# A change to a kernel

A Trainium2 kernel in raw Bass. Each change is traced through the code before it is run; then its result is given, and at the end why.

## The inputs

From the reference program:

~~~python
kernel_name = 'mk_hybrid_d1_jaxref_r8_0b7c15'
~~~

The reference program's inputs, by name, type and shape:

~~~text
L0_attn_a_hidden_states: float32 [8, 512, 128]
L0_attn_a_Wq: float32 [128, 1024]
L0_attn_a_Wk: float32 [128, 1024]
L0_attn_a_Wv: float32 [128, 1024]
L0_attn_a_Wo: float32 [1024, 128]
L0_attn_a_rel_bias_table: float32 [32, 16]
L0_attn_b_Wq: float32 [128, 128]
L0_attn_b_bq: float32 [128]
L0_attn_b_Wk: float32 [128, 128]
L0_attn_b_bk: float32 [128]
L0_attn_b_Wv: float32 [128, 128]
L0_attn_b_bv: float32 [128]
L0_attn_b_dist_emb: float32 [255, 8]
L0_attn_b_Wo: float32 [128, 128]
L0_attn_b_bo: float32 [128]
L0_attn_b_ln_gamma: float32 [128]
L0_attn_b_ln_beta: float32 [128]
L0_ffn_wqkv: float32 [2, 128, 1536]
L0_ffn_q_scale: float32 [2, 64]
L0_ffn_k_scale: float32 [2, 64]
L0_ffn_wo: float32 [2, 512, 128]
L0_ffn_ln_g: float32 [2, 128]
L0_ffn_ln_b: float32 [2, 128]
L0_ffn_w1: float32 [2, 128, 682]
L0_ffn_b1: float32 [2, 682]
L0_ffn_w2: float32 [2, 341, 128]
L0_ffn_b2: float32 [2, 128]
~~~

## The kernel

This version passes the check below. Parts that the changes do not touch are left out, as marked.

~~~python
from contextlib import ExitStack
import numpy as np
import concourse.bass as bass
from concourse import mybir
ALU = mybir.AluOpType
ACT = mybir.ActivationFunctionType
AX = mybir.AxisListType
F32 = mybir.dt.float32
I32 = mybir.dt.int32
P = 128
BATCH, SEQ, DIM = 8, 512, 128
LT = SEQ // P
NT = BATCH * LT
# ... lines 14 to 17 left out
BUCKETS = 32
TABLE_W = SEQ + (LT - 1) * P
DIST_W = 2 * SEQ
HF, DF = 8, 64
INNER = HF * DF
PAIRS_F = HF // 2
WINDOW = 64
KEYS = P + WINDOW
HID = 341
CHUNKS = [(0, 128), (128, 128), (256, HID - 256)]
# ... lines 28 to 30 left out
LN_EPS = 1e-5
L2_EPS = 1e-24
HB, DB = 16, 8
DIST_B = 255
SPLIT_ORDER = ([0, 0, 1, 1, 0, 2], [0, 1, 0, 1, 2, 0])
# ... lines 36 to 46 left out
def program(nc, arg):
    stack = ExitStack()
    phase = ExitStack()
    def sem(name):
        return stack.enter_context(nc.semaphore(name))
# ... lines 52 to 57 left out
    def starting(name, n):
        s = sem(name)
        START[s] = n
        return s
# ... lines 62 to 65 left out
    ident = keep("ident", [P, P])
    ps = stack.enter_context(nc.psum_tensor("ps", [P, 8, 512], F32))
    x_loaded, out_stored = sem("x_loaded"), sem("out_stored")
    ident_ready, phase_done = sem("ident_ready"), sem("phase_done")
    residual_added, gate = sem("residual_added"), sem("gate")
# ... lines 71 to 80 left out
    RSQRT_STEPS = 10
# ... lines 82 to 86 left out
    def rsqrt(dve, out, v, t, step, at):
        nc.vector.tensor_scalar(out.bitcast(I32), v.bitcast(I32), -0.5, 1597463007.0,
                                ALU.mult, ALU.add).then_inc(step, 1)
        for k in range(3):
            dve.wait_ge(step, at + 1 + 3 * k)
            nc.vector.tensor_tensor(t[0], out, out, ALU.mult).then_inc(step, 1)
            dve.wait_ge(step, at + 2 + 3 * k)
            nc.vector.scalar_tensor_tensor(t[1], t[0], -0.5, v, ALU.mult, ALU.mult).then_inc(step, 1)
            dve.wait_ge(step, at + 3 + 3 * k)
            nc.vector.scalar_tensor_tensor(out, t[1], 1.5, out, ALU.add, ALU.mult).then_inc(step, 1)
        dve.wait_ge(step, at + RSQRT_STEPS)
    def vector_ln(dve, k, kt=None, src=None, eps=LN_EPS):
        src = xs if src is None else src
        with dve.Fori(0, BATCH // 2) as bb:
            for q in range(2):
# ... lines 102 to 113 left out
                at = i * (RSQRT_STEPS + 1)
# ... lines 115 to 145 left out
    def sb(name, shape, dt=F32):
        return phase.enter_context(nc.sbuf_tensor(name, shape, dt))
# ... lines 148 to 226 left out
    def tensor_attn_a(pe):
# ... lines 228 to 261 left out
        def mix_values(u, par, lt):
# ... lines 263 to 273 left out
        def row_scales(u, par, busy):
# ... lines 275 to 327 left out
    def scalar_attn_a(act):
# ... lines 329 to 349 left out
        def step(s, par, first, last):
            if not last:
                move_q(s + 1, 1 - par)
            for a in range(8):
# ... lines 354 to 359 left out
                if a % 2 == 1:
                    out, src, place, use = moved_probs(s, a)
                    place.wait_full(act, use)
                    nc.scalar.activation(out, src, ACT.Copy).then_inc(place.emptied, 1)
# ... lines 364 to 370 left out
    def vector_attn_a(dve):
# ... lines 372 to 374 left out
        def bias_and_min(u, par, a):
# ... lines 376 to 381 left out
            dve.sem_inc(gate, 1)
            z = TABLE_W - SEQ - lt * P
            nc.vector.tensor_tensor_reduce(out=a_s[:, r, :], in0=ps[:, h, :], in1=a_table[:, par, h, z:z + SEQ],
                                           scale=1.0, scalar=BIG, op0=ALU.add, op1=ALU.min,
# ... lines 386 to 389 left out
        def move_out(u, par):
# ... lines 391 to 393 left out
            nc.vector.tensor_tensor(a_oT[:, :], ps[:, 4 + par, :], a_scale[:, :], ALU.mult).then_inc(a_oT_moved, 1)
        def add_to_x(u):
            dve.wait_ge(a_out_full, u + 1)
            dve.wait_ge(a_x_added, u + 1)
            rows = xs[:, bass.ts(u // PAIRS_A, LT), :].rearrange("p t d -> p (t d)")
            nc.vector.tensor_tensor(rows, rows, ps[:, QV_BANK, :], ALU.add).then_inc(a_x_added, 1)
        def step(s, par, first, last):
            if not last:
                move_k(s + 1, 1 - par)
            for a in range(8):
                if a < 7:
                    bias_and_min(s, par, a + 1)
                elif not last:
                    bias_and_min(s + 1, 1 - par, 0)
                if a % 2 == 0:
                    out, src, place, use = moved_probs(s, a)
                    place.wait_full(dve, use)
                    nc.vector.tensor_copy(out, src).then_inc(place.emptied, 1)
# ... lines 412 to 427 left out
    f_wqkv = sb("f_wqkv", [P, 3 * INNER])
    f_wo = sb("f_wo", [P, PAIRS_F, DIM])
    f_w1 = sb("f_w1", [P, 2 * HID])
    f_w2 = sb("f_w2", [P, 3, DIM])
    f_ln = sb("f_ln", [P, 2])
    f_b1 = sb("f_b1", [P, 2, 3])
    f_b2 = sb("f_b2", [P, DIM])
    f_gain = sb("f_gain", [P, 2, DF])
    f_angle = sb("f_angle", [P, 2, LT, 2, DF])
    f_cs = sb("f_cs", [P, 2, LT, 2, DF])
    f_mask = sb("f_mask", [P, 2, KEYS])
# ... lines 439 to 447 stand in the diff
    f_qk = sb("f_qk", [P, 2 * INNER])
    f_qT = sb("f_qT", [P, 2, PAIRS_F, P])
    f_kT = sb("f_kT", [P, PAIRS_F, WINDOW + SEQ])
    f_v = sb("f_v", [P, 2, INNER])
    f_vb = sb("f_vb", [P, 2, INNER])
    f_s = sb("f_s", [P, 2, 2, KEYS])
    f_min = sb("f_min", [P, 2, 2])
    f_p = sb("f_p", [P, 2, 2, KEYS])
    f_sum = sb("f_sum", [P, 2, HF])
    f_rsum = sb("f_rsum", [P, 2, HF])
    f_pT = sb("f_pT", [P, 2, 4, P])
    f_scale = sb("f_scale", [P, SEQ])
    f_oT = sb("f_oT", [P, SEQ])
# ... lines 461 to 469 stand in the diff
    f_hid = sb("f_hid", [P, 3, P])
# ... lines 471 to 515 stand in the diff
            before(l, layer)
            ffn_layer(eng, layer, step)
            if after is not None:
                after(layer)
            barrier(eng, layer + F_BARRIER[call])
    def sync_ffn_const(sp):
        sp.dma_start(f_angle[:, 0, :, :, :], arg["rotary"][0]).then_inc(f_const_loaded, 16)
        sp.dma_start(f_angle[:, 1, :, :, :], arg["rotary"][1]).then_inc(f_const_loaded, 16)
        sp.dma_start(f_mask[:, :, :], arg["window_mask"]).then_inc(f_const_loaded, 16)
    def sync_ffn(sp, call):
# ... lines 526 to 532 stand in the diff
            sp.dma_start(f_wo[:, :, :], arg["L0_ffn_wo"][l].rearrange("(c p) n -> p c n", p=P)).then_inc(done, 16)
            sp.dma_start(f_w1[:, :], arg["L0_ffn_w1"][l]).then_inc(done, 16)
            for c, (at, w) in enumerate(CHUNKS):
                sp.dma_start(f_w2[0:w, c, :], arg["L0_ffn_w2"][l, at:at + w, :]).then_inc(done, 16)
                for half in range(2):
                    sp.dma_start(f_b1[0:w, half, c:c + 1],
                                 arg["L0_ffn_b1"][l, half * HID + at:half * HID + at + w].unsqueeze(1)).then_inc(done, 16)
            sp.dma_start(f_ln[:, 0:1], arg["L0_ffn_ln_g"][l].unsqueeze(1)).then_inc(done, 16)
            sp.dma_start(f_ln[:, 1:2], arg["L0_ffn_ln_b"][l].unsqueeze(1)).then_inc(done, 16)
            sp.dma_start(f_b2[:, :], arg["L0_ffn_b2"][l].unsqueeze(0).broadcast_to([P, DIM])).then_inc(done, 16)
# ... lines 543 to 549 stand in the diff
            hold(sp, f_pv, a.g * 4 + 4)
            sp.dma_start(f_vb[0:WINDOW, 1 - a.par, :], f_v[WINDOW:P, a.par, :]).then_inc(f_vb_loaded[1 - a.par], 16)
        def after(layer):
            for q in range(2):
                hold(sp, f_vb_loaded[q], (layer + 1) * (8 * NT) + 16)
# ... lines 555 to 563 stand in the diff
            for h in range(2):
                swap = slice((1 - h) * 32, (1 - h) * 32 + 32)
                nc.gpsimd.tensor_tensor(f_cs[:, 0, :, :, h * 32:h * 32 + 32], f_angle[:, 0, :, :, h * 32:h * 32 + 32],
                                        f_gain[:, :, h * 32:h * 32 + 32].unsqueeze(1).broadcast_to([P, LT, 2, 32]),
                                        ALU.mult).then_inc(f_tabled, 1)
# ... lines 569 to 583 stand in the diff
                nc.gpsimd.tensor_tensor(f_rot[:, :], f_rc[:, :], f_rs[:, :], ALU.add).then_inc(f_rotated, 1)
                pool.wait_ge(f_rotated, a.g + 2)
                pool.wait_ge(f_rn_ready, a.g + 1)
# ... lines 587 to 606 stand in the diff
            r = i % 2
            pe.wait_ge(f_exped, b.g * 8 + 2 * i + 6)
            pe.wait_ge(f_pT_moved, b.g * 4 + i + 1)
            for h in range(2):
                nc.tensor.transpose(ps[:, 4, h * P:(h + 1) * P], f_p[:, r, h, WINDOW:KEYS], ident[:, :])
                last = nc.tensor.transpose(ps[0:WINDOW, 4, (2 + h) * P:(3 + h) * P], f_p[:, r, h, 0:WINDOW], ident[:, :])
            last.then_inc(f_pT_full, 1)
        def mix_values(b, i):
            if i == 0:
                pe.wait_ge(f_v_moved, b.g + 1)
                pe.wait_ge(f_vb_loaded[b.par], b.g * 8 + (16 if b.par == 0 else 24))
                pe.wait_ge(f_oT_moved, b.g + 1)
            pe.wait_ge(f_pT_moved, b.g * 4 + i + 2)
            for n, vals in enumerate((f_v, f_vb)):
                for h in range(2):
                    c = (2 * i + h) * DF
# ... lines 623 to 718 stand in the diff
                act.wait_ge(f_inverted, b.g + 1)
            act.wait_ge(f_pT_full, b.g * 4 + i + 1)
            for h in range(2):
# ... lines 722 to 747 stand in the diff
                if a.par == 0:
                    act.wait_ge(f_vb_loaded[1], a.g * 8 + 16)
                else:
                    act.wait_ge(f_vb_loaded[0], a.g * 8 + 8)
                copy(f_v[:, a.par, :], ps[:, V, :], f_v_moved)
            if b is not None:
                exps(b, 1)
                move_probs(b, 1)
# ... lines 756 to 788 stand in the diff
            dve.wait_ge(f_scored, b.g * 4 + i + 1)
# ... lines 790 to 796 stand in the diff
        def move_probs(b, i):
            dve.wait_ge(f_pT_full, b.g * 4 + i + 3)
# ... lines 799 to 864 stand in the diff
                nc.vector.tensor_copy(f_kT[:, :, WINDOW + a.lt * P:WINDOW + (a.lt + 1) * P],
                                      ps[:, 1, :].rearrange("p (i l) -> p i l", l=P)).then_inc(f_kT_moved, 1)
# ... lines 867 to 879 stand in the diff
    UNITS_B = BATCH * HB // QB
    STACK = 6 * DB
    WIN = SEQ + P
    EW = 2 * SEQ
    BF16 = mybir.dt.bfloat16
    split_dram = nc.dram_tensor("split_qk", [BATCH, 2, 3, P, SEQ], BF16).ap()
    stack_dram = nc.dram_tensor("stack_qk", [UNITS_B, 2, STACK, QB, SEQ], BF16).ap()
    rel_dram = [nc.dram_tensor("rel_q", [BATCH, LT, HB, P, WIN], F32).ap(),
                nc.dram_tensor("rel_k", [BATCH, LT, HB, P, WIN], F32).ap()]
    b_v_all = sb("b_v_all", [P, NT, DIM])
    b_wo = sb("b_wo", [P, HB // QB, DIM])
# ... lines 891 to 900 left out
    b_w = sbs("b_w", [P, 3, DIM])
    b_col = sbs("b_col", [P, 2])
    b_colq = sbs("b_colq", [P, 1])
    b_bv = sbs("b_bv", [P, DIM])
    b_bo = sbs("b_bo", [P, DIM])
# ... lines 906 to 916 left out
    def sync_b_prep(sp):
        done = b_const_loaded
        sp.wait_ge(b_pads, 2)
        for n in range(2):
            for c in range(2):
                sp.dma_start(b_onehot[:, n, c, :], arg["emb_onehot"][n, c * P:(c + 1) * P, :]).then_inc(done, 16)
        for g in range(6):
            sp.dma_start(b_emb[:, 0, g, :], arg["L0_attn_b_dist_emb"][0:P, :]).then_inc(done, 16)
            sp.dma_start(b_emb[0:DIST_B - P, 1, g, :], arg["L0_attn_b_dist_emb"][P:DIST_B, :]).then_inc(done, 16)
        sp.dma_start(b_pick[:, :, :], arg["stack_pick"]).then_inc(done, 16)
        for n, w in enumerate(("L0_attn_b_Wq", "L0_attn_b_Wk", "L0_attn_b_Wv")):
            sp.dma_start(b_w[:, n, :], arg[w]).then_inc(done, 16)
        for n, w in enumerate(("L0_attn_b_bq", "L0_attn_b_bk")):
            sp.dma_start(b_col[:, n:n + 1], arg[w].unsqueeze(1)).then_inc(done, 16)
        sp.dma_start(b_bv[:, :], arg["L0_attn_b_bv"].unsqueeze(0).broadcast_to([P, DIM])).then_inc(done, 16)
        sp.dma_start(b_bo[:, :], arg["L0_attn_b_bo"].unsqueeze(0).broadcast_to([P, DIM])).then_inc(done, 16)
        for h in range(QB):
            sp.dma_start(b_wo[32 * h:32 * h + DB, :, :],
                         arg["L0_attn_b_Wo"].rearrange("(q h c) n -> h c q n", h=QB, c=DB)[h]).then_inc(done, 16)
# ... lines 936 to 939 left out
    def tensor_b_prep(pe):
        pe.wait_ge(b_const_loaded, 16 * B_CONST)
        for n in range(2):
            for half in range(2):
                for c in range(2):
                    last = nc.tensor.matmul(ps[0:STACK, 2 * n + half, :], b_emb[:, c, :, :].rearrange("p g c -> p (g c)"),
                                            b_onehot[:, n, c, half * 512:(half + 1) * 512], start=(c == 0), stop=(c == 1))
            last.then_inc(b_e_full, 1)
    def vector_b_prep(dve):
# ... lines 949 to 956 left out
        for n in range(2):
# ... lines 958 to 965 left out
            for k in (1, 2):
                out = b_e[:, n, :] if k == 2 else b_e32[:, 1, :]
                src = b_e32[:, 0, :] if k == 1 else b_e32[:, 1, :]
# ... lines 969 to 973 left out
    def sync_b0(sp):
        def step(b, q, i):
            hold(sp, b_v_moved, b + 1)
            sp.dma_start(b_in[:, q, :], b_yT[:, bass.ts(b, SEQ)]).then_inc(b_in_loaded[q], 16)
            hold(sp, b_split, b * 3 + 9)
            for n in range(2):
                sp.dma_start(split_dram[b, n].rearrange("s p t -> p s t"),
                             b_spl[:, q, :, n * SEQ:(n + 1) * SEQ]).then_inc(b_split_stored[q], 16)
# ... lines 982 to 986 left out
        def step(b, q, i):
            pe.wait_ge(b_in_loaded[q], i * 16 + 16)
            pe.wait_ge(b_qk_moved, b * 2 + 2)
            pe.wait_ge(b_v_moved, b + 1)
            for n in range(2):
                nc.tensor.matmul(ps[:, 4 * q + n, :], b_w[:, n, :], b_in[:, q, :], start=True, stop=True)
            for rt in range(LT):
                last = nc.tensor.matmul(ps[:, 4 * q + 2, rt * P:(rt + 1) * P], b_in[:, q, rt * P:(rt + 1) * P],
                                        b_w[:, 2, :], start=True, stop=True)
            last.then_inc(b_proj_full, 1)
        b0_loop(pe, step)
    def scalar_b0(act):
        act.wait_ge(b_const_loaded, 16 * B_CONST)
        act.wait_ge(b_e_step, 1)
        def step(b, q, i):
# ... lines 1002 to 1005 left out
            nc.scalar.activation(b_qk32[:, q, SEQ:2 * SEQ], ps[:, 4 * q + 1, :], ACT.Identity,
                                 bias=b_col[:, 1:2]).then_inc(b_qk_moved, 1)
# ... lines 1008 to 1014 left out
    def pool_b0(pool):
        def step(b, q, i):
            for k in range(2):
                pool.wait_ge(b_split, b * 3 + 7 + k)
                src = b_qk32[:, q, :] if k == 0 else b_res[:, q, 0, :]
                nc.gpsimd.tensor_tensor(b_res[:, q, k, :], src, b_spl[:, q, k, :], ALU.subtract).then_inc(b_resid, 1)
        b0_loop(pool, step)
    def vector_b0(dve):
        def step(b, q, i):
            dve.wait_ge(b_proj_full, b + 1)
            nc.vector.tensor_tensor(b_v_all[:, bass.ts(b, LT), :], ps[:, 4 * q + 2, :].rearrange("p (t d) -> p t d", t=LT),
                                    b_bv[:, :].unsqueeze(1).broadcast_to([P, LT, DIM]), ALU.add).then_inc(b_v_moved, 1)
# ... lines 1027 to 1042 left out
    def sync_b1_loads(pool):
        def step(u, q, i):
            hold(pool, b_st_stored[q], i * 32 + 32)
            hold(pool, b_rel_full[0], u * 16 + 16)
            hold(pool, b_rel_full[1], u * 16 + 16)
            for n in range(2):
                for g in range(6):
                    at = (n * 3 + SPLIT_ORDER[n][g]) * (P * SEQ)
                    src = bass.AP(split_dram.tensor, (u // QB) * (6 * P * SEQ) + (u % QB) * (QB * DB * SEQ) + at,
                                  [[SEQ, DB], [DB * SEQ, QB], [1, SEQ]])
                    pool.dma_start(b_st[n][DB * g:DB * g + DB, q, :, :], src).then_inc(b_st_loaded[q], 16)
        unit_loop(pool, step)
    def sync_b1(sp):
        def step(u, q, i):
            hold(sp, b_st_loaded[q], i * 192 + 192)
            for n in range(2):
                sp.dma_start(stack_dram[u, n], b_st[n][:, q, :, :]).then_inc(b_st_stored[q], 16)
            for lt in range(LT):
                for n in range(2):
                    hold(sp, b_rel_moved[n], u * 16 + (lt * QB + QB + 2))
                    dst = bass.AP(rel_dram[n].tensor,
                                  (u // QB) * (LT * HB * P * WIN) + (u % QB) * (QB * P * WIN) + lt * (HB * P * WIN),
                                  [[WIN, P], [P * WIN, QB], [1, WIN]])
                    sp.dma_start(dst, b_stage[n][:, lt % 2, :, :]).then_inc(b_rel_stored[n][lt % 2], 16)
# ... lines 1067 to 1071 left out
    def tensor_b1(pe):
        def step(u, q, i):
            pe.wait_ge(b_st_loaded[q], i * 192 + 192)
            for lt in range(LT):
                at = EW - WIN - lt * P
                for h in range(QB):
                    for n in range(2):
                        bank = 4 * n + 2 * (h % 2)
# ... lines 1080 to 1085 left out
    def moves_b1(eng, n, move):
        def step(u, q, i):
            for lt in range(LT):
                eng.wait_ge(b_rel_stored[n][lt % 2], u * 32 + (16 * (lt // 2) + 16))
                for h in range(QB):
                    bank = 4 * n + 2 * (h % 2)
                    eng.wait_ge(b_rel_full[n], u * 16 + (lt * QB + h + 33))
                    move(b_stage[n][:, lt % 2, h, :], ps[:, bank:bank + 2, :].rearrange("p b n -> p (b n)")[:, 0:WIN])\
                        .then_inc(b_rel_moved[n], 1)
# ... lines 1095 to 1128 left out
    def pool_b2(pool):
        nc.gpsimd.memset(c_v[:, :, :, :, :], 0.0).then_inc(c_pad, 1)
        pool.wait_ge(c_pad, 1)
        def step(u, q, i):
# ... lines 1133 to 1135 left out
            for rt in range(LT):
                src = bass.AP(rel_dram[1].tensor, (u // QB) * (LT * HB * P * WIN) + (u % QB) * (QB * P * WIN)
# ... lines 1138 to 1145 left out
    def sync_b2(sp):
        def step(u, q, i):
            for lt in range(LT):
                hold(sp, c_biased, u * TILES + (QB * lt + 4))
                src = bass.AP(rel_dram[0].tensor, (u // QB) * (LT * HB * P * WIN) + (u % QB) * (QB * P * WIN)
                              + (lt * HB * P * WIN + P - 1), [[WIN - 1, P], [P * WIN, QB], [1, SEQ]])
                sp.dma_start(c_rq[:, lt % 2, :, :], src).then_inc(c_rq_loaded[lt % 2], 16)
        unit_loop(sp, step)
    def tensor_b2(pe):
# ... lines 1155 to 1172 left out
        def mix_values(u, q, lt):
# ... lines 1174 to 1183 left out
        def row_scales(u, q):
            pe.wait_ge(c_inverted, u + 1)
            pe.wait_ge(c_scale_moved, u + 1)
            for lt in range(LT):
                for h in range(QB):
                    a = lt * QB + h
                    last = nc.tensor.matmul(ps[32 * h:32 * h + 32, 6, lt * P:(lt + 1) * P],
                                            c_rsum[:, q, a:a + 1].broadcast_to([P, 32]), ident[:, :],
                                            start=True, stop=True)
            last.then_inc(c_scale_full, 1)
# ... lines 1194 to 1225 left out
    def scalar_b2(act):
# ... lines 1227 to 1236 left out
        def step(s, q, first, last):
            for a in range(TILES):
# ... lines 1239 to 1242 left out
                if a % 2 == 1:
                    out, src = moved_probs_b(a)
# ... lines 1245 to 1251 left out
    def vector_b2(dve):
# ... lines 1253 to 1275 left out
        def step(s, q, first, last):
            for a in range(TILES):
# ... lines 1278 to 1281 left out
                if a % 2 == 0:
                    out, src = moved_probs_b(a)
# ... lines 1284 to 1305 left out
        def step(b, q, i):
            gain, shift = (d_gain[:, n, :].unsqueeze(1).broadcast_to([P, LT, DIM]) for n in range(2))
            rows = y[:, bass.ts(b, LT), :]
            hold(pool, ln_rows_done, b * LT + (3 * BATCH * LT + 3 * LT))
            nc.gpsimd.tensor_tensor(rows, ln_rows[:, q, :, :], gain, ALU.mult).then_inc(ln_copied, 1)
            hold(pool, ln_copied, b + (3 * BATCH + 3))
            nc.gpsimd.tensor_tensor(rows, rows, shift, ALU.add).then_inc(d_shifted, 1)
        b0_loop(pool, step)
    def vector_b3(dve):
        vector_ln(dve, 3, src=y, eps=B_EPS)
# ... lines 1316 to 1447 left out
    half, exact = BUCKETS // 2, BUCKETS // 4
# ... lines 1449 to 1455 left out
    half = np.arange(0, DF, 2, dtype=f)
# ... lines 1457 to 1500 left out
~~~

## The check

Each version is built for the chip and then run in the instruction-level simulator with its race detector on. The run must end, and the outputs must be finite and agree with the reference within bounds. A version can fail by a data race, a semaphore race, a deadlock, NaN or inf, wrong values, a read of memory that it has not written, or a refusal by the build. The simulator fills memory that was never written with NaN and refuses most reads of bytes that still belong to an earlier tile.

## Change 1, to the kernel above

~~~diff
--- before.py
+++ after.py
@@ -439,9 +439,9 @@
     f_x = sb("f_x", [P, LT, DIM])
     f_hT = sb("f_hT", [P, SEQ + 1])
     f_sq = sb("f_sq", [P, 2 * INNER])
-    f_ss = sb("f_ss", [P, 2, 16])
-    f_rn = sb("f_rn", [P, 16])
-    f_t = sb("f_t", [P, 2, 16])
+    f_ss = sb("f_ss", [P, 2, 17])
+    f_rn = sb("f_rn", [P, 17])
+    f_t = sb("f_t", [P, 2, 17])
     f_rc = sb("f_rc", [P, 2 * INNER])
     f_rs = sb("f_rs", [P, 2 * INNER])
     f_rot = sb("f_rot", [P, 2 * INNER])
@@ -461,9 +461,6 @@
     f_h2T = sb("f_h2T", [P, SEQ + 1])
     f_st = sb("f_st", [P, 6])
     f_mv = sb("f_mv", [P, 2])
-    f_var = sb("f_var", [P, 1])
-    f_rstd = sb("f_rstd", [P, 1])
-    f_t2 = sb("f_t2", [P, 2])
     f_hn = sb("f_hn", [P, DIM])
     f_hnT = sb("f_hnT", [P, DIM])
     f_gelu = sb("f_gelu", [P, 3, P])
@@ -471,45 +468,50 @@
     f_xb = sb("f_xb", [P, 2, DIM])
     f_const_loaded, f_w_loaded, f_zeros, f_tabled = sem("f_const_loaded"), sem("f_w_loaded"), sem("f_zeros"), sem("f_tabled")
     F_LOADS = 17
+    F_ZEROS = 7
     f_x_read = sem("f_x_read")
-    f_xT_full, f_xT_moved = sem("f_xT_full"), sem("f_xT_moved")
+    f_xT_full, f_xT_moved = sem("f_xT_full"), starting("f_xT_moved", 2)
     f_qk_full, f_squared, f_turned = sem("f_qk_full"), sem("f_squared"), starting("f_turned", 3)
-    f_norm_step, f_rn_ready = starting("f_norm_step", RSQRT_STEPS + 2), sem("f_rn_ready")
+    f_ss_step, f_rsqrt_step, f_rn_ready = starting("f_ss_step", 2), sem("f_rsqrt_step"), sem("f_rn_ready")
     f_rotated, f_normed = starting("f_rotated", 1), starting("f_normed", 1)
     f_v_full, f_v_moved, f_vb_loaded = sem("f_v_full"), sem("f_v_moved"), [starting("f_vb_loaded0", 16), starting("f_vb_loaded1", 16)]
     f_qkT_full, f_qT_moved, f_kT_moved = starting("f_qkT_full", 1), starting("f_qT_moved", 2), starting("f_kT_moved", 1)
     f_scored, f_masked, f_exped = sem("f_scored"), starting("f_masked", 2), starting("f_exped", 4)
     f_pT_full, f_pT_moved, f_pv = starting("f_pT_full", 2), starting("f_pT_moved", 1), starting("f_pv", 4)
-    f_inverted, f_scale_full, f_scale_moved = starting("f_inverted", 2), sem("f_scale_full"), sem("f_scale_moved")
+    f_inverted, f_scale_full, f_scale_moved = starting("f_inverted", 2), starting("f_scale_full", 2), sem("f_scale_moved")
     f_oT_moved, f_out_full, f_x_mid = starting("f_oT_moved", 1), sem("f_out_full"), sem("f_x_mid")
-    f_x2T_full, f_x2T_moved, f_h2_full = sem("f_x2T_full"), sem("f_x2T_moved"), sem("f_h2_full")
+    f_x2T_full, f_x2T_moved, f_h2_full = sem("f_x2T_full"), starting("f_x2T_moved", 2), sem("f_h2_full")
     f_ln_step, f_hn_ready = sem("f_ln_step"), starting("f_hn_ready", 1)
-    f_hnT_full, f_hnT_moved = starting("f_hnT_full", 1), sem("f_hnT_moved")
+    f_hnT_full, f_hnT_moved = starting("f_hnT_full", 1), starting("f_hnT_moved", 1)
     f_gate_full, f_value_full, f_gelued, f_hid_ready = (sem("f_gate_full"), sem("f_value_full"), starting("f_gelued", 3),
                                                         starting("f_hid_ready", 3))
     f_ff_full, f_xb_ready, f_y_stored = starting("f_ff_full", 1), sem("f_xb_ready"), starting("f_y_stored", 4)
-    LN_STEPS_F = RSQRT_STEPS + 3
-    NORM_STEPS = RSQRT_STEPS + 2
-    XT, V, HN, VALUE, SCALE = 6, 6, 6, 6, 6
-    X2T, H2, GATE, FF, OUT = 7, 7, 7, 7, 7
+    SCORES, SCALE, V, VALUE, GATE = 2, 3, 3, 3, 7
+    xT, x2T, h2, hnT = (ps[:, 6, n * P:(n + 1) * P] for n in range(4))
+    result = ps[:, 7, 3 * P:4 * P]
     class Tile:
         def __init__(self, t, layer, lt):
-            self.t, self.g, self.lt, self.par = t, t + layer * NT, lt, lt % 2
+            self.t, self.g, self.lt, self.par, self.layer = t, t + layer * NT, lt, lt % 2, layer
+        def next(self):
+            return Tile(self.t + 1, self.layer, (self.lt + 1) % LT)
+        def is_last(self):
+            return isinstance(self.t, int) and self.t == NT - 1
+    LAGS = {"a": 0, "b": 1, "d": 2, "c": 3}
+    F_PIPE = NT + 3
     def ffn_layer(eng, layer, step):
-        def run(s, m, **kind):
-            a = Tile(s, layer, m % LT) if kind.get("a", True) else None
-            b = Tile(s - 1, layer, (m - 1) % LT) if kind.get("b", True) else None
-            c = Tile(s - 2, layer, (m - 2) % LT) if kind.get("c", True) else None
-            step(a, b, c)
-        run(0, 0, b=False, c=False)
-        run(1, 1, c=False)
+        def run(s, m, kinds="abdc"):
+            step(s + layer * F_PIPE, *(Tile(s - LAGS[k], layer, (m - LAGS[k]) % LT) if k in kinds else None
+                                       for k in "abdc"))
+        run(0, 0, "a")
+        run(1, 1, "ab")
+        run(2, 2, "abd")
         with eng.Fori(0, (NT - 4) // 4) as i:
             for q in range(4):
-                run(i * 4 + 2 + q, 2 + q)
-        run(NT - 2, NT - 2)
+                run(i * 4 + 3 + q, 3 + q)
         run(NT - 1, NT - 1)
-        run(NT, NT, a=False)
-        run(NT + 1, NT + 1, a=False, b=False)
+        run(NT, NT, "bdc")
+        run(NT + 1, NT + 1, "dc")
+        run(NT + 2, NT + 2, "c")
     def ffn_layers(eng, call, step, before, after=None):
         with eng.Fori(0, DEPTH) as l:
             layer = l + call * DEPTH
@@ -526,7 +528,7 @@
         n_const = 48 * (call + 1)
         sync_ffn_const(sp)
         sp.wait_ge(f_const_loaded, n_const)
-        sp.wait_ge(f_zeros, 6 * (call + 1))
+        sp.wait_ge(f_zeros, F_ZEROS * (call + 1))
         def before(l, layer):
             done = f_w_loaded
             sp.dma_start(f_wqkv[:, :], arg["L0_ffn_wqkv"][l]).then_inc(done, 16)
@@ -543,7 +545,7 @@
             for n, name in enumerate(("L0_ffn_q_scale", "L0_ffn_k_scale")):
                 row = arg[name][l].unsqueeze(0)
                 sp.dma_start(f_gain[:, n, :], row.broadcast_to([P, DF])).then_inc(done, 16)
-        def step(a, b, c):
+        def step(n, a, b, d, c):
             if a is None:
                 return
             hold(sp, f_v_moved, a.g + 1)
@@ -555,9 +557,9 @@
         ffn_layers(sp, call, step, before, after)
     def pool_ffn(pool, call):
         for n, buf in enumerate((f_hT[DIM // 2:P, 0:1], f_h2T[DIM // 2:P, 0:1], f_qT[:, :, :, :], f_kT[:, :, 0:WINDOW],
-                                 f_vb[:, :, :], f_pT[:, :, :, :])):
-            nc.gpsimd.memset(buf, 0.0).then_inc(f_zeros, 1)
-            pool.wait_ge(f_zeros, 6 * call + n + 1)
+                                 f_vb[:, :, :], f_pT[:, :, :, :], f_ss[:, 1, :])):
+            nc.gpsimd.memset(buf, 1.0 if n == 6 else 0.0).then_inc(f_zeros, 1)
+            pool.wait_ge(f_zeros, F_ZEROS * call + n + 1)
         def before(l, layer):
             pool.wait_ge(f_w_loaded, (layer + 1) * (16 * F_LOADS))
             pool.wait_ge(f_const_loaded, 48 * (call + 1))
@@ -569,15 +571,20 @@
                 nc.gpsimd.tensor_tensor(f_cs[:, 1, :, :, h * 32:h * 32 + 32], f_angle[:, 1, :, :, h * 32:h * 32 + 32],
                                         f_gain[:, :, swap].unsqueeze(1).broadcast_to([P, LT, 2, 32]),
                                         ALU.mult).then_inc(f_tabled, 1)
-        def step(a, b, c):
-            if a is not None:
-                pool.wait_ge(f_y_stored, a.g + 1)
-                pool.sem_inc(gate, 1)
-                nc.gpsimd.tensor_copy(f_x[:, a.lt, :], y[:, a.t, :]).then_inc(f_x_read, 1)
+            load_x(Tile(0, layer, 0))
+        def load_x(a):
+            nc.gpsimd.tensor_copy(f_x[:, a.lt, :], y[:, a.t, :]).then_inc(f_x_read, 1)
+        def step(n, a, b, d, c):
             if c is not None:
                 pool.wait_ge(f_x_mid, c.g + 1)
                 pool.wait_ge(f_y_stored, c.g + 3)
                 nc.gpsimd.tensor_tensor(f_xb[:, c.par, :], f_x[:, c.lt, :], f_b2[:, :], ALU.add).then_inc(f_xb_ready, 1)
+            if a is not None and not a.is_last():
+                if c is not None:
+                    pool.wait_ge(f_x2T_full, c.g + 1)
+                    pool.wait_ge(f_xb_ready, c.g + 1)
+                    pool.sem_inc(gate, 1)
+                load_x(a.next())
             if a is not None:
                 pool.wait_ge(f_turned, a.g * 3 + 6)
                 pool.wait_ge(f_normed, a.g + 1)
@@ -587,20 +594,21 @@
                 pool.wait_ge(f_qkT_full, a.g + 1)
                 nc.gpsimd.tensor_tensor(f_qk[:, :].rearrange("p (h d) -> p h d", d=DF),
                                         f_rot[:, :].rearrange("p (h d) -> p h d", d=DF),
-                                        f_rn[:, :].unsqueeze(2).broadcast_to([P, 16, DF]), ALU.mult).then_inc(f_normed, 1)
+                                        f_rn[:, 0:16].unsqueeze(2).broadcast_to([P, 16, DF]),
+                                        ALU.mult).then_inc(f_normed, 1)
         ffn_layers(pool, call, step, before)
     def tensor_ffn(pe, call):
         mm = nc.tensor.matmul
         def before(l, layer):
             pe.wait_ge(f_w_loaded, (layer + 1) * (16 * F_LOADS))
-            pe.wait_ge(f_zeros, 6 * (call + 1))
+            pe.wait_ge(f_zeros, F_ZEROS * (call + 1))
         def scores(b, i):
             if i == 0:
                 pe.wait_ge(f_qT_moved, b.g * 2 + 4)
                 pe.wait_ge(f_kT_moved, b.g + 2)
             pe.wait_ge(f_masked, b.g * 8 + 2 * i + 2)
             for h in range(2):
-                last = mm(ps[:, 2 + h, 0:KEYS], f_qT[:, h, i, :], f_kT[:, i, b.lt * P:b.lt * P + KEYS],
+                last = mm(ps[:, SCORES, h * KEYS:(h + 1) * KEYS], f_qT[:, h, i, :], f_kT[:, i, b.lt * P:b.lt * P + KEYS],
                           start=True, stop=True)
             last.then_inc(f_scored, 1)
         def transpose_probs(b, i):
@@ -623,96 +631,116 @@
                     last = mm(ps[64 * h:64 * h + 64, 5, i * P:(i + 1) * P], vals[:, b.par, c:c + DF],
                               f_pT[:, i % 2, 2 * n + h, :], start=(n == 0), stop=(n == 1))
             last.then_inc(f_pv, 1)
-        def step(a, b, c):
+        def row_scales(a, d, c):
+            pe.wait_ge(f_inverted, d.g + 3)
+            if c is not None:
+                pe.wait_ge(f_hid_ready, c.g * 3 + 3)
+            else:
+                pe.wait_ge(f_v_moved, a.g)
+            for i in range(HF):
+                last = mm(ps[64 * (i % 2):64 * (i % 2) + 64, SCALE, (i // 2) * P:(i // 2 + 1) * P],
+                          f_rsum[:, d.par, i:i + 1].broadcast_to([P, DF]), ident[:, :], start=True, stop=True)
+            last.then_inc(f_scale_full, 1)
+        def join_heads(d, c):
+            pe.wait_ge(f_oT_moved, d.g + 2)
+            if c is not None:
+                pe.wait_ge(f_y_stored, c.g + 4)
+            for i in range(PAIRS_F):
+                last = mm(result, f_oT[:, i * P:(i + 1) * P], f_wo[:, i, :], start=(i == 0), stop=(i == PAIRS_F - 1))
+            last.then_inc(f_out_full, 1)
+        def mlp_up(a, d, c):
+            pe.wait_ge(f_hnT_moved, c.g + 2)
+            pe.wait_ge(f_gelued, c.g * 3 + 3)
+            if a is not None:
+                pe.wait_ge(f_v_moved, a.g + 1)
+            elif d is not None:
+                pe.wait_ge(f_scale_moved, d.g + 1)
+            else:
+                pe.wait_ge(f_hid_ready, c.g * 3 + 3)
+            for half, full in ((1, f_gate_full), (0, f_value_full)):
+                for n, (at, w) in enumerate(CHUNKS):
+                    last = mm(ps[0:w, GATE if half else VALUE, n * P:(n + 1) * P],
+                              f_w1[:, half * HID + at:half * HID + at + w], f_hnT[:, :], start=True, stop=True)
+                last.then_inc(full, 1)
+        def mlp_down(d, c):
+            pe.wait_ge(f_hid_ready, c.g * 3 + 6)
+            if d is not None:
+                pe.wait_ge(f_x_mid, d.g + 1)
+            else:
+                pe.wait_ge(f_y_stored, c.g + 4)
+            for n, (at, w) in enumerate(CHUNKS):
+                last = mm(result, f_hid[0:w, n, :], f_w2[0:w, n, :], start=(n == 0), stop=(n == 2))
+            last.then_inc(f_ff_full, 1)
+        def step(n, a, b, d, c):
             if a is not None:
                 pe.wait_ge(f_x_read, a.g + 1)
-                if b is not None:
-                    pe.wait_ge(f_v_moved, a.g)
-                    if c is not None:
-                        pe.wait_ge(f_scale_moved, a.g - 1)
-                nc.tensor.transpose(ps[:, XT, 0:P], f_x[:, a.lt, :], ident[:, :]).then_inc(f_xT_full, 1)
+                pe.wait_ge(f_xT_moved, a.g * 2 + 2)
+                nc.tensor.transpose(xT, f_x[:, a.lt, :], ident[:, :]).then_inc(f_xT_full, 1)
+            if c is not None:
+                pe.wait_ge(f_x_mid, c.g + 1)
+                pe.wait_ge(f_x2T_moved, c.g * 2 + 2)
+                nc.tensor.transpose(x2T, f_x[:, c.lt, :], ident[:, :]).then_inc(f_x2T_full, 1)
+            if d is not None:
+                row_scales(a, d, c)
             if b is not None:
                 scores(b, 0)
-            if c is not None:
-                pe.wait_ge(f_x_mid, c.g + 1)
-                nc.tensor.transpose(ps[:, X2T, 0:P], f_x[:, c.lt, :], ident[:, :]).then_inc(f_x2T_full, 1)
             if a is not None:
-                pe.wait_ge(f_xT_moved, a.g * 2 + 2)
+                pe.wait_ge(f_xT_moved, a.g * 2 + 4)
                 pe.wait_ge(f_qT_moved, a.g * 2 + 2)
                 pe.wait_ge(f_kT_moved, a.g + 1)
                 h = f_hT[:, a.lt * P:(a.lt + 1) * P]
                 mm(ps[:, 0, :], h, f_wqkv[:, 0:INNER], start=True, stop=True)
                 mm(ps[:, 1, :], h, f_wqkv[:, INNER:2 * INNER], start=True, stop=True).then_inc(f_qk_full, 1)
+            if c is not None:
+                pe.wait_ge(f_x2T_moved, c.g * 2 + 4)
+                pe.wait_ge(f_hn_ready, c.g + 1)
+                nc.tensor.transpose(h2, f_h2T[:, c.lt * P:(c.lt + 1) * P], ident[:, :]).then_inc(f_h2_full, 1)
+            if a is not None:
+                if d is not None:
+                    pe.wait_ge(f_scale_moved, d.g + 1)
+                elif b is not None:
+                    pe.wait_ge(f_v_moved, a.g)
                 mm(ps[:, V, :], h, f_wqkv[:, 2 * INNER:3 * INNER], start=True, stop=True).then_inc(f_v_full, 1)
             if b is not None:
                 transpose_probs(b, 0)
                 scores(b, 1)
-            if c is not None:
-                pe.wait_ge(f_x2T_moved, c.g * 2 + 2)
-                nc.tensor.transpose(ps[:, H2, 0:P], f_h2T[:, c.lt * P:(c.lt + 1) * P], ident[:, :]).then_inc(f_h2_full, 1)
+            if d is not None:
+                join_heads(d, c)
             if b is not None:
+                mix_values(b, 0)
                 transpose_probs(b, 1)
                 scores(b, 2)
-                mix_values(b, 0)
             if c is not None:
                 pe.wait_ge(f_hn_ready, c.g + 2)
-                if a is not None:
-                    pe.wait_ge(f_v_moved, a.g + 1)
-                else:
-                    pe.wait_ge(f_scale_moved, c.g + 1)
-                nc.tensor.transpose(ps[:, HN, 0:P], f_hn[:, :], ident[:, :]).then_inc(f_hnT_full, 1)
+                pe.wait_ge(f_hnT_moved, c.g + 1)
+                nc.tensor.transpose(hnT, f_hn[:, :], ident[:, :]).then_inc(f_hnT_full, 1)
             if b is not None:
                 transpose_probs(b, 2)
                 scores(b, 3)
                 mix_values(b, 1)
             if c is not None:
-                pe.wait_ge(f_hnT_moved, c.g + 1)
-                for half, full in ((1, f_gate_full), (0, f_value_full)):
-                    for n, (at, w) in enumerate(CHUNKS):
-                        last = mm(ps[0:w, GATE if half else VALUE, n * P:(n + 1) * P],
-                                  f_w1[:, half * HID + at:half * HID + at + w], f_hnT[:, :], start=True, stop=True)
-                    last.then_inc(full, 1)
+                mlp_up(a, d, c)
+            if a is not None:
+                pe.wait_ge(f_normed, a.g + 2)
+                for k in range(2):
+                    for i in range(PAIRS_F):
+                        last = nc.tensor.transpose(ps[:, k, i * P:(i + 1) * P],
+                                                   f_qk[:, k * INNER + i * P:k * INNER + (i + 1) * P], ident[:, :])
+                last.then_inc(f_qkT_full, 1)
             if b is not None:
                 transpose_probs(b, 3)
-            if a is not None:
-                pe.wait_ge(f_normed, a.g + 2)
-                for n in range(2):
-                    for i in range(PAIRS_F):
-                        last = nc.tensor.transpose(ps[:, n, i * P:(i + 1) * P],
-                                                   f_qk[:, n * INNER + i * P:n * INNER + (i + 1) * P], ident[:, :])
-                last.then_inc(f_qkT_full, 1)
-            if b is not None:
                 mix_values(b, 2)
             if c is not None:
-                pe.wait_ge(f_hid_ready, c.g * 3 + 6)
-                for n, (at, w) in enumerate(CHUNKS):
-                    last = mm(ps[:, FF, 0:DIM], f_hid[0:w, n, :], f_w2[0:w, n, :], start=(n == 0), stop=(n == 2))
-                last.then_inc(f_ff_full, 1)
+                mlp_down(d, c)
             if b is not None:
                 mix_values(b, 3)
-                pe.wait_ge(f_inverted, b.g + 3)
-                if c is not None:
-                    pe.wait_ge(f_hid_ready, c.g * 3 + 6)
-                elif a is not None:
-                    pe.wait_ge(f_v_moved, a.g + 1)
-                for i in range(HF):
-                    last = mm(ps[64 * (i % 2):64 * (i % 2) + 64, SCALE, (i // 2) * P:(i // 2 + 1) * P],
-                              f_rsum[:, b.par, i:i + 1].broadcast_to([P, DF]), ident[:, :], start=True, stop=True)
-                last.then_inc(f_scale_full, 1)
-                pe.wait_ge(f_oT_moved, b.g + 2)
-                if c is not None:
-                    pe.wait_ge(f_y_stored, c.g + 5)
-                for i in range(PAIRS_F):
-                    last = mm(ps[:, OUT, 0:DIM], f_oT[:, i * P:(i + 1) * P], f_wo[:, i, :],
-                              start=(i == 0), stop=(i == PAIRS_F - 1))
-                last.then_inc(f_out_full, 1)
         ffn_layers(pe, call, step, before)
     def scalar_ffn(act, call):
         def copy(out, src, done):
             nc.scalar.activation(out, src, ACT.Copy).then_inc(done, 1)
         def before(l, layer):
             act.wait_ge(f_w_loaded, (layer + 1) * (16 * F_LOADS))
-            act.wait_ge(f_zeros, 6 * (call + 1))
+            act.wait_ge(f_zeros, F_ZEROS * (call + 1))
         def exps(b, i):
             r = i % 2
             if i == 0:
@@ -722,26 +750,30 @@
                 act.wait_ge(f_masked, b.g * 8 + 2 * i + h + 3)
                 nc.scalar.activation(f_p[:, r, h, :], f_s[:, r, h, :], ACT.Exp, bias=f_min[:, r, h:h + 1], scale=-1.0,
                                      accum_out=f_sum[:, b.par, 2 * i + h:2 * i + h + 1]).then_inc(f_exped, 1)
-        def shifted(buf, bank, tile, done):
+        def shifted(buf, src, tile, done):
             at, half = tile.lt * P, DIM // 2
-            copy(buf[0:half, at:at + P], ps[0:half, bank, 0:P], done)
-            copy(buf[half:P, at + 1:at + P + 1], ps[half:P, bank, 0:P], done)
+            copy(buf[0:half, at:at + P], src[0:half, :], done)
+            copy(buf[half:P, at + 1:at + P + 1], src[half:P, :], done)
         def move_probs(b, i):
             act.wait_ge(f_pT_full, b.g * 4 + i + 3)
             nc.scalar.activation(f_pT[:, i % 2, 0:2, :].rearrange("p h l -> p (h l)"), ps[:, 4, 0:2 * P], ACT.Copy)
             copy(f_pT[0:WINDOW, i % 2, 2:4, :].rearrange("p h l -> p (h l)"), ps[0:WINDOW, 4, 2 * P:4 * P], f_pT_moved)
-        def step(a, b, c):
+        def step(n, a, b, d, c):
             if a is not None:
                 act.wait_ge(f_xT_full, a.g + 1)
-                shifted(f_hT, XT, a, f_xT_moved)
+                shifted(f_hT, xT, a, f_xT_moved)
+            if c is not None:
+                act.wait_ge(f_x2T_full, c.g + 1)
+                shifted(f_h2T, x2T, c, f_x2T_moved)
+            if d is not None:
+                act.wait_ge(f_scale_full, d.g + 3)
+                act.wait_ge(f_oT_moved, d.g + 1)
+                copy(f_scale[:, :], ps[:, SCALE, :], f_scale_moved)
             if b is not None:
                 exps(b, 0)
-            if c is not None:
-                act.wait_ge(f_x2T_full, c.g + 1)
-                shifted(f_h2T, X2T, c, f_x2T_moved)
             if a is not None:
                 act.wait_ge(f_qk_full, a.g + 1)
-                act.wait_ge(f_norm_step, a.g * NORM_STEPS + 1)
+                act.wait_ge(f_ss_step, a.g * 2 + 1)
                 nc.scalar.activation(f_sq[:, :], ps[:, 0:2, :].rearrange("p b n -> p (b n)"),
                                      ACT.Square).then_inc(f_squared, 1)
                 act.wait_ge(f_v_full, a.g + 1)
@@ -756,33 +788,29 @@
                 exps(b, 2)
             if c is not None:
                 act.wait_ge(f_hnT_full, c.g + 2)
-                nc.scalar.activation(f_hnT[:, :], ps[:, HN, 0:P], ACT.Identity, bias=f_ln[:, 1:2],
+                nc.scalar.activation(f_hnT[:, :], hnT, ACT.Identity, bias=f_ln[:, 1:2],
                                      scale=f_ln[:, 0:1]).then_inc(f_hnT_moved, 1)
             if b is not None:
                 exps(b, 3)
             if c is not None:
                 act.wait_ge(f_gate_full, c.g + 1)
                 act.wait_ge(f_hid_ready, c.g * 3 + 3)
-                for n, (at, w) in enumerate(CHUNKS):
-                    nc.scalar.activation(f_gelu[0:w, n, :], ps[0:w, GATE, n * P:(n + 1) * P], ACT.Gelu,
-                                         bias=f_b1[0:w, 1, n:n + 1]).then_inc(f_gelued, 1)
-            if b is not None:
-                move_probs(b, 3)
+                for k, (at, w) in enumerate(CHUNKS):
+                    nc.scalar.activation(f_gelu[0:w, k, :], ps[0:w, GATE, k * P:(k + 1) * P], ACT.Gelu,
+                                         bias=f_b1[0:w, 1, k:k + 1]).then_inc(f_gelued, 1)
             if a is not None:
                 act.wait_ge(f_qkT_full, a.g + 2)
                 for h in range(2):
                     rows = slice(64 * h, 64 * h + 64)
                     copy(f_qT[rows, h, :, :].rearrange("p i l -> p (i l)"), ps[rows, 0, :], f_qT_moved)
             if b is not None:
-                act.wait_ge(f_scale_full, b.g + 1)
-                act.wait_ge(f_oT_moved, b.g + 1)
-                copy(f_scale[:, :], ps[:, SCALE, :], f_scale_moved)
+                move_probs(b, 3)
         ffn_layers(act, call, step, before)
     def vector_ffn(dve, call):
         tt, ts, stt = nc.vector.tensor_tensor, nc.vector.tensor_scalar, nc.vector.scalar_tensor_tensor
         def before(l, layer):
             dve.wait_ge(f_w_loaded, (layer + 1) * (16 * F_LOADS))
-            dve.wait_ge(f_zeros, 6 * (call + 1))
+            dve.wait_ge(f_zeros, F_ZEROS * (call + 1))
             dve.wait_ge(f_tabled, (layer + 1) * 4)
         def mask_and_min(b, i):
             r = i % 2
@@ -790,7 +818,7 @@
             dve.wait_ge(f_exped, b.g * 8 + 2 * i + 2)
             dve.sem_inc(gate, 1)
             for h in range(2):
-                nc.vector.tensor_tensor_reduce(out=f_s[:, r, h, :], in0=ps[:, 2 + h, 0:KEYS],
+                nc.vector.tensor_tensor_reduce(out=f_s[:, r, h, :], in0=ps[:, SCORES, h * KEYS:(h + 1) * KEYS],
                                                in1=f_mask[:, 1 if b.lt == 0 else 0, :], scale=1.0, scalar=BIG,
                                                op0=ALU.add, op1=ALU.min, accum_out=f_min[:, r, h:h + 1]
                                                ).then_inc(f_masked, 1)
@@ -799,66 +827,87 @@
             nc.vector.tensor_copy(f_pT[:, i % 2, 0:2, :].rearrange("p h l -> p (h l)"), ps[:, 4, 0:2 * P])
             nc.vector.tensor_copy(f_pT[0:WINDOW, i % 2, 2:4, :].rearrange("p h l -> p (h l)"),
                                   ps[0:WINDOW, 4, 2 * P:4 * P]).then_inc(f_pT_moved, 1)
-        def turn(a):
-            dve.wait_ge(f_squared, a.g + 1)
+        qk = ps[:, 0:2, :].rearrange("p b (h d) -> p b h d", d=DF)
+        def turn_cos(a):
+            dve.wait_ge(f_qk_full, a.g + 1)
             dve.wait_ge(f_rotated, a.g + 1)
-            qk = ps[:, 0:2, :].rearrange("p b (h d) -> p b h d", d=DF)
-            out_c = f_rc[:, :].rearrange("p (b h d) -> p b h d", b=2, d=DF)
-            out_s = f_rs[:, :].rearrange("p (b h d) -> p b h d", b=2, d=DF)
-            tt(out_c, qk, f_cs[:, 0, a.lt, :, :].unsqueeze(2).broadcast_to([P, 2, HF, DF]), ALU.mult).then_inc(f_turned, 1)
+            tt(f_rc[:, :].rearrange("p (b h d) -> p b h d", b=2, d=DF), qk,
+               f_cs[:, 0, a.lt, :, :].unsqueeze(2).broadcast_to([P, 2, HF, DF]), ALU.mult).then_inc(f_turned, 1)
+        def turn_sin(a):
+            out = f_rs[:, :].rearrange("p (b h d) -> p b h d", b=2, d=DF)
             for h in range(2):
                 to, src = slice(h * 32, h * 32 + 32), slice((1 - h) * 32, (1 - h) * 32 + 32)
-                tt(out_s[:, :, :, to], qk[:, :, :, src],
+                tt(out[:, :, :, to], qk[:, :, :, src],
                    f_cs[:, 1, a.lt, :, to].unsqueeze(2).broadcast_to([P, 2, HF, 32]), ALU.mult).then_inc(f_turned, 1)
-        def inverse_norms(a):
-            at = (a.g + 1) * NORM_STEPS
-            nc.vector.tensor_reduce(f_ss[:, 0, :], f_sq[:, :].rearrange("p (h d) -> p h d", d=DF), AX.X,
-                                    ALU.add).then_inc(f_norm_step, 1)
-            dve.wait_ge(f_norm_step, at + 1)
-            dve.wait_ge(f_normed, a.g + 1)
-            ts(f_ss[:, 1, :], f_ss[:, 0, :], L2_EPS, None, ALU.max).then_inc(f_norm_step, 1)
-            dve.wait_ge(f_norm_step, at + 2)
-            rsqrt(dve, f_rn[:, :], f_ss[:, 1, :], [f_t[:, 0, :], f_t[:, 1, :]], f_norm_step, at + 2)
-            dve.sem_inc(f_rn_ready, 1)
-        def layer_norm(c):
-            at = c.g * LN_STEPS_F
-            src = ps[:, H2, 0:P]
+        def sum_squares(a):
+            dve.wait_ge(f_squared, a.g + 1)
+            nc.vector.tensor_reduce(f_ss[:, 0, 0:16], f_sq[:, :].rearrange("p (h d) -> p h d", d=DF), AX.X,
+                                    ALU.add).then_inc(f_ss_step, 1)
+        def clamp_squares(a):
+            dve.wait_ge(f_ss_step, a.g * 2 + 3)
+            ts(f_ss[:, 1, 0:16], f_ss[:, 0, 0:16], L2_EPS, None, ALU.max).then_inc(f_ss_step, 1)
+        def statistics(c):
+            at = c.g * 3
             dve.wait_ge(f_h2_full, c.g + 1)
-            nc.vector.bn_stats(f_st[:, :], src).then_inc(f_ln_step, 1)
+            nc.vector.bn_stats(f_st[:, :], h2).then_inc(f_ln_step, 1)
             dve.wait_ge(f_ln_step, at + 1)
             dve.wait_ge(f_hn_ready, c.g + 1)
             dve.sem_inc(gate, 1)
             nc.vector.bn_aggr(f_mv[:, :], f_st[:, :]).then_inc(f_ln_step, 1)
             dve.wait_ge(f_ln_step, at + 2)
-            ts(f_var[:, :], f_mv[:, 1:2], LN_EPS, None, ALU.add).then_inc(f_ln_step, 1)
-            dve.wait_ge(f_ln_step, at + 3)
-            rsqrt(dve, f_rstd[:, :], f_var[:, :], [f_t2[:, 0:1], f_t2[:, 1:2]], f_ln_step, at + 3)
-            dve.wait_ge(f_hnT_full, c.g + 1)
-            ts(f_hn[:, :], src, f_mv[:, 0:1], f_rstd[:, 0:1], ALU.subtract, ALU.mult).then_inc(f_hn_ready, 1)
-        def step(a, b, c):
+            ts(f_ss[:, 1, 16:17], f_mv[:, 1:2], LN_EPS, None, ALU.add).then_inc(f_ln_step, 1)
+        def inverse_roots(n, a, c):
+            if a is not None:
+                dve.wait_ge(f_ss_step, a.g * 2 + 4)
+                dve.wait_ge(f_normed, a.g + 1)
+            if c is not None:
+                dve.wait_ge(f_ln_step, c.g * 3 + 3)
+                if a is None:
+                    dve.wait_ge(f_normed, c.layer * NT + (NT + 1))
+            rsqrt(dve, f_rn[:, :], f_ss[:, 1, :], [f_t[:, 0, :], f_t[:, 1, :]], f_rsqrt_step, n * RSQRT_STEPS)
+            if a is not None:
+                dve.sem_inc(f_rn_ready, 1)
+        def step(n, a, b, d, c):
+            if d is not None:
+                dve.wait_ge(f_scale_moved, d.g + 1)
+                dve.wait_ge(f_pv, d.g * 4 + 8)
+                tt(f_oT[:, :], ps[:, 5, :], f_scale[:, :], ALU.mult).then_inc(f_oT_moved, 1)
             if b is not None:
                 mask_and_min(b, 0)
             if a is not None:
-                turn(a)
+                turn_cos(a)
+            if c is not None:
+                statistics(c)
             if b is not None:
                 move_probs(b, 0)
                 mask_and_min(b, 1)
             if a is not None:
-                inverse_norms(a)
-            if c is not None:
-                layer_norm(c)
+                turn_sin(a)
+                sum_squares(a)
+            if d is not None:
+                dve.wait_ge(f_out_full, d.g + 1)
+                tt(f_x[:, d.lt, :], f_x[:, d.lt, :], result, ALU.add).then_inc(f_x_mid, 1)
+            if a is not None:
+                clamp_squares(a)
             if b is not None:
                 mask_and_min(b, 2)
+            if a is not None or c is not None:
+                inverse_roots(n, a, c)
+            if c is not None:
+                dve.wait_ge(f_hnT_full, c.g + 1)
+                ts(f_hn[:, :], h2, f_mv[:, 0:1], f_rn[:, 16:17], ALU.subtract, ALU.mult).then_inc(f_hn_ready, 1)
+            if b is not None:
                 mask_and_min(b, 3)
                 move_probs(b, 2)
                 dve.wait_ge(f_exped, b.g * 8 + 12)
+                dve.wait_ge(f_scale_full, b.g + 1)
                 nc.vector.reciprocal(f_rsum[:, b.par, :], f_sum[:, b.par, :]).then_inc(f_inverted, 1)
             if c is not None:
                 dve.wait_ge(f_value_full, c.g + 1)
                 dve.wait_ge(f_ff_full, c.g + 1)
-                for n, (at, w) in enumerate(CHUNKS):
-                    dve.wait_ge(f_gelued, c.g * 3 + n + 4)
-                    stt(f_hid[0:w, n, :], ps[0:w, VALUE, n * P:(n + 1) * P], f_b1[0:w, 0, n:n + 1], f_gelu[0:w, n, :],
+                for k, (at, w) in enumerate(CHUNKS):
+                    dve.wait_ge(f_gelued, c.g * 3 + k + 4)
+                    stt(f_hid[0:w, k, :], ps[0:w, VALUE, k * P:(k + 1) * P], f_b1[0:w, 0, k:k + 1], f_gelu[0:w, k, :],
                         ALU.add, ALU.mult).then_inc(f_hid_ready, 1)
             if a is not None:
                 dve.wait_ge(f_qkT_full, a.g + 2)
@@ -867,13 +916,7 @@
             if c is not None:
                 dve.wait_ge(f_ff_full, c.g + 2)
                 dve.wait_ge(f_xb_ready, c.g + 1)
-                tt(y[:, c.t, :], ps[:, FF, 0:DIM], f_xb[:, c.par, :], ALU.add).then_inc(f_y_stored, 1)
-            if b is not None:
-                dve.wait_ge(f_scale_moved, b.g + 1)
-                dve.wait_ge(f_pv, b.g * 4 + 8)
-                tt(f_oT[:, :], ps[:, 5, :], f_scale[:, :], ALU.mult).then_inc(f_oT_moved, 1)
-                dve.wait_ge(f_out_full, b.g + 1)
-                tt(f_x[:, b.lt, :], f_x[:, b.lt, :], ps[:, OUT, 0:DIM], ALU.add).then_inc(f_x_mid, 1)
+                tt(y[:, c.t, :], result, f_xb[:, c.par, :], ALU.add).then_inc(f_y_stored, 1)
         ffn_layers(dve, call, step, before)
     phase.close()
     QB = 4
~~~

### Trace

1. Hunks in order.
 - Buffers: f_ss, f_rn and f_t widen from 16 to 17 columns; f_var, f_rstd and f_t2 go.
 - Semaphores and banks: start values for f_xT_moved, f_x2T_moved, f_scale_full and f_hnT_moved; f_norm_step splits into f_ss_step and f_rsqrt_step. SCORES=2; SCALE=V=VALUE=3; xT, x2T, h2, hnT share bank 6; GATE and `result` share bank 7.
 - Loop: four stages, lags a0 b1 d2 c3, 35 steps per layer.
 - Sync: new step arguments, F_ZEROS=7.
 - Pool: seventh memset, load_x one tile ahead, narrowed f_rn read.
 - PE: row_scales, join_heads, mlp_up, mlp_down, new order.
 - ACT: new order, scale copy moved to stage d.
 - DVE: turn split, a shared rsqrt, oT and x_mid moved to stage d.

2. Loop coverage. Static runs are s=0,1,2; the Fori of 7 trips gives s=3..30; then 31..34. Tile a runs 0..31, b at s=1..32, d at 2..33, c at 3..34. In the Fori m=3+q, so lt is right because each trip adds 4. Every kinds string matches its step.

3. f_x loading. f_x_read gets one increment in `before` and one at each of a=0..30, which is 32 per layer. `is_last` is true only for the int 31. Does load_x(a+1) overwrite a live slot? Slot (a+1)%4 held c=a-3. With c present Pool waits `f_x2T_full, c.g + 1` and `f_xb_ready, c.g + 1`, so both readers are done, and the DVE addition is earlier through f_x_mid. Tiles 1..3 of a layer load with c None. For slot 0 and slot 1 Pool's last wait, `f_y_stored, c.g + 3` at c=31, reaches 34: start 4 plus 30 tiles, so tiles 0..29 are finished. Slots 2 and 3 (tiles 30, 31) rest on `barrier(eng, ...)`, whose body is left out.

4. The removed `f_y_stored, a.g + 1` also ordered y reads against the previous layer's writes. Tile 0 is covered by the count of 34 above; later tiles are covered likewise, and tiles 30 and 31 by waits in the new layer (c.g+3 with c.t near 26). Closed.

5. f_ss and f_rn. Pool memsets f_ss[:,1,:] to 1.0 (n==6), and DVE waits `F_ZEROS * (call + 1)`. At s=0 column 16 is therefore 1.0 and finite; later it holds stale finite values when c is None. f_ss_step starts at 2: tile g's reduce makes 2g+3 and its clamp 2g+4, which match the waits; ACT's 2g+1 means the previous reduce read f_sq. f_ln_step takes 3 per c and waits 3g+1, 2, 3. f_rsqrt_step takes 10 per step, and all 35 steps have a or c, so n*10 with n=s+35*layer is exact.

6. f_rn overwrite. Pool reads columns 0:16; DVE waits `f_normed, a.g + 1` (start 1), or NT*(layer+1)+1 when a is None. Column 16 is read by the f_hn instruction; the next statistics waits f_hn_ready c.g+1. Both close. Two pointer scalars there are both fp32, so they have the same dtype, as the Trainium skill's VectorE page asks.

7. Bank 3. Sequence per step: SCALE, V, VALUE. SCALE waits the previous f_hid_ready, V waits f_scale_moved d.g+1, VALUE waits f_v_moved a.g+1. Transition s=3: f_hid_ready c.g*3+3 is met from the start; is V of tile 2 copied? `f_inverted, d.g + 3` for d=1 follows f_exped of b=1, issued at s=2 on ACT after that V copy; the exps and copy share ACT's FIFO queue, so this holds provided that queue's completions are in order. At s=2, `f_v_moved, a.g` covers tile 1. At s=33 and 34 the else branches cover it.

8. Scale chain: f_scale_full starts at 2. Reciprocal of b waits b.g+1, so row_scales of b-2 has read that f_rsum parity. ACT waits d.g+3, PE's own increment for d. f_oT_moved: ACT waits d.g+1, PE join d.g+2, mix_values b.g+1. All agree.

9. Bank 7. join_heads waits f_y_stored c.g+4, the previous y. GATE writing waits f_hnT_moved c.g+2, which follows f_hn_ready, issued on DVE after x_mid. mlp_down waits f_x_mid d.g+1 and f_hid_ready c.g*3+6, after all gelus. Nothing interleaves inside either accumulation group.

10. Bank 6. h2 waits x2T moved and f_hn_ready c.g+1; hnT waits f_hn_ready c.g+2 and f_hnT_moved c.g+1. Does x2T's write avoid ACT's read of xT? PE issues x2T right after xT, waiting only f_x_mid and the old f_x2T_moved; ACT starts on f_xT_full. These are different columns of one bank with no order. The Trainium skill's PSUM page calls simultaneous PE write and ACT read in one bank and quadrant a collision. The bytes are disjoint, and a 128-column transpose is short beside the semaphore handoff, so actual overlap is possible but not certain. This stays open.

11. Banks 0 and 1. turn_cos now waits f_qk_full instead of f_squared, so it may read beside ACT's Square. The same page measures read against read as a collision; as memory accesses two reads do not race. qkT writes later wait f_normed, which follows both readers through f_turned and f_rn_ready. This too stays open as a bank matter only.

12. Deadlock, middle step. PE: xT, x2T, SCALE, scores0. ACT: xT, x2T, scale copy, exps0. DVE: oT, mask0, cos, statistics, move0, mask1. Of this step's work on other engines, PE's qk, h2 and V need only the ACT work above; transpose0 needs exps0. join needs oT; mix0 needs move0; transpose1 needs exps1, which ACT reaches after V. DVE then does x_mid, mask2, roots, hn; PE's hnT needs hn, transpose2 needs exps2, and scores3 feeds mask3. mlp_up needs ACT's hnT copy. qkT needs f_normed from Pool, whose inputs are already issued. ACT's qT copy precedes move3, matching PE's qkT before transpose3. hid, kT, down and y follow. No cycle.

13. Probability slots. move2 (slot 0) waits f_pT_full, and PE issued mix0 before transpose1; move3 follows mix1; the next move0 follows mix2. f_hid reuse waits f_ff_full c.g+1. Scores take 2*192=384 columns of bank 2, guarded by f_masked.

14. Names: loops that shadowed n now use k, and PE's h stays the f_hT slice until the V matmul. New operands are fp32, in memories their engines can reach.

15. Forecast: counts, data orders and the deadlock walk close. The riskiest new access is load_x's early overwrite of f_x, closed by `pool.wait_ge(f_x2T_full, c.g + 1)` and the f_xb_ready wait. The leading risk is a bank conflict in bank 6, then banks 0 and 1, should the check treat unordered disjoint accesses in one bank as a race. A pass is more likely.

Verdict before the run: it passes the check (chance of passing: 62 in 100).

### Result

The version failed with a data race.

~~~text
PsumBankConflict: PSUM bank conflict (core 0): Activation READ(ps) and the earlier DVE READ(ps) both use PSUM bank 0, partitions 0-31, and nothing orders them: the earlier instruction is DVE instruction #1905 and engine Activation is only synchronized with DVE instructions through #1904.
Prior Instruction I-10965 : DVE TensorTensor wait:S[f_rotated]>=R[DVE_tmp_10961] out=[dt.float32@f_rc_set:[[1024, 128], [1, 1024]]] in=[dt.float32@ps_set:[[4096, 128], [1, 1024]], dt.float32@f_cs_set:[[1024, 128], [64, 2], [0, 8], [1, 64]]] op=AluOpType.mult  update:S[f_turned]++1
Current Instruction I-7844 : ACT Activation wait:S[f_ss_step]>=R[Activation_tmp_7841] out=[dt.float32@f_sq_set:[[1024, 128], [1, 1024]]] in=[dt.float32@ps_set:[[4096, 128], [1, 1024]], 0, 1, 0] func=ActivationFunctionType.Square  update:S[f_squared]++1
~~~

## Trying a fix

Step 11 found it: bank 0 is read by `turn_cos` (DVE #1905) and ACT's `Square`, which knows DVE only through #1904. The repair orders these reads through `f_squared`. Step 10's bank 6 overlap, the same slip, needs `f_xT_moved` before `x2T`.

~~~diff
--- before.py
+++ after.py
@@ -680,4 +680,6 @@
                 pe.wait_ge(f_x_mid, c.g + 1)
                 pe.wait_ge(f_x2T_moved, c.g * 2 + 2)
+                if a is not None:
+                    pe.wait_ge(f_xT_moved, a.g * 2 + 4)
                 nc.tensor.transpose(x2T, f_x[:, c.lt, :], ident[:, :]).then_inc(f_x2T_full, 1)
             if d is not None:
@@ -830,5 +832,5 @@
         qk = ps[:, 0:2, :].rearrange("p b (h d) -> p b h d", d=DF)
         def turn_cos(a):
-            dve.wait_ge(f_qk_full, a.g + 1)
+            dve.wait_ge(f_squared, a.g + 1)
             dve.wait_ge(f_rotated, a.g + 1)
             tt(f_rc[:, :].rearrange("p (b h d) -> p b h d", b=2, d=DF), qk,
~~~

`Square` precedes both turns, which share DVE's queue. With start 2, `a.g * 2 + 4` counts both ACT copies of `xT`, so `x2T` cannot meet them in bank 6. Neither wait closes a cycle: `Square` needs only `mask_and_min(b, 0)`, issued before `turn_cos`, and the copies need only `f_xT_full`. Banks 3 and 7 appear ordered. A conflict resting on left-out lines remains the main risk. Chance of passing: 85 in 100.

The patched version passed the check.

The pass confirms that the two edits together satisfy the check; neither was run alone, so the bank 6 wait is not proven necessary, and the patched version was not run on a chip. The patch cures the fault and gives up the overlap of `turn_cos` with `Square`. The forecast's "needs only `mask_and_min(b, 0)`" is false: `Square` also waits `f_qk_full` and `f_ss_step`. Neither of these depends on the same tile's `turn_cos`, so the conclusion that no cycle closes stands. The `f_squared` wait in `sum_squares` is now redundant.

## Why change 1 failed

The deciding rule is that two engines in one PSUM bank and quadrant need an order, two reads included. It comes from the message and from the Trainium skill's PSUM page, which measured ScalarE-read with VectorE-read raising `PSUM_COLLISION`, mostly with wrong data, so on a chip overlapping reads can raise the error and return wrong data. Before the change, `f_squared` at the head of `turn` protected banks 0 and 1, and `XT` and `X2T` lay in separate banks.

The trace in hindsight. Step 11 found the exact pair and even cited the read-against-read rule, then kept it "as a bank matter only" because "as memory accesses two reads do not race". The result reports that bank matter as a data race, so the missing order decided it. The step also left out `turn_sin`, which reads the same two banks before the `f_squared` wait in `sum_squares`.

Step 10 rightly found bank 6 unordered, but left it open by weighing how likely overlap was, although the check asks for order. The patched version supplies that order too. The message does not name this pair, so a failure from it alone is likely but was not run.

Step 15 then described the leftovers as "unordered disjoint accesses", which is false for banks 0 and 1: `Square` and `turn_cos` read the same bytes. It forecast a pass with two unordered bank pairs open.

To carry over. When a change moves a wait later, swaps it for an earlier semaphore or puts two results into one bank, list every PSUM access by two engines in the same bank and quadrant, two reads included, and require an order between each pair; disjoint columns or unlikely overlap do not close it.
